# A change to a kernel

A Trainium2 kernel in raw Bass. Each change is traced through the code before it is run; then its result is given, and at the end why.

## The inputs

From the reference program:

~~~python
kernel_name = 'mk_adaln_ffn_d1_seqx_r8_8ae90f'
~~~

The reference program's inputs, by name, type and shape:

~~~text
x: float32 [32, 32, 256]
itok_B_0_6: int32 [32]
L0_cond_W: float32 [256, 256]
L0_cond_A: float32 [8, 16, 256]
L0_cond_Bm: float32 [8, 256, 16]
L0_cond_scalings: float32 [8]
L0_ffn_router_w: float32 [16, 256]
L0_ffn_w_gate: float32 [16, 256, 176]
L0_ffn_w_up: float32 [16, 256, 176]
L0_ffn_w_down: float32 [16, 176, 256]
L0_ffn_sh_gate: float32 [256, 704]
L0_ffn_sh_up: float32 [256, 704]
L0_ffn_sh_down: float32 [704, 256]
L0_ffn_sh_gate_w: float32 [256, 1]
~~~

## The kernel

This version passes the check below. Parts that the changes do not touch are left out, as marked.

~~~python
from contextlib import ExitStack
import concourse.bass as bass
from concourse import mybir
F32 = mybir.dt.float32
F32R = mybir.dt.float32r
I32 = mybir.dt.int32
U32 = mybir.dt.uint32
BF16 = mybir.dt.bfloat16
FP16 = mybir.dt.float16
ALU = mybir.AluOpType
ACT = mybir.ActivationFunctionType
AX_X = mybir.AxisListType.X
P = 128
HALF = 512
TOP_K = 4
def adaln_moe_ffn(nc, x, adapter_idx, cond_w, cond_a, cond_b, scalings, router_w, w_gate, w_up,
                  w_down, sh_gate, sh_up, sh_down, sh_gate_w, out):
    B, T, D = x.shape
    N = B * T
    NT = N // P
    KD = D // P
    NH = N // HALF
    TPH = HALF // P
    NA, RANK, _ = cond_a.shape
    E, _, I = w_gate.shape
    IS = sh_gate.shape[1]
    SF = IS // P
    SR = IS - SF * P
    SHARED = SF + 1
    TILES = (N * TOP_K - E) // P + E
    PAD = P
    ROW = D + E
    IR = I - P
    RING = 4
    LAPS = (TILES - 4 - 3) // RING
    LG = 32
    LOADS = 2
    EL = E // LOADS
    assert NA * RANK == P and 2 * SR == P and NH == 2 and KD == 2 and NT == 8 and 0 < IR <= P
    assert N * TOP_K <= TILES * P and P == 1 << 7 and TILES == RING * LAPS + 7
    BH = B // NH
    x_tok = x.rearrange("b t d -> (b t) d").rearrange("(n p) d -> p n d", p=P)
    out_tok = out.rearrange("b t d -> (b t) d").rearrange("(n p) d -> p n d", p=P)
    h_rows = nc.dram_tensor("h_rows", [N + PAD, ROW], F32, kind="Internal").ap()
    sums = [nc.dram_tensor(f"sums{b}", [N + PAD, D], F32, kind="Internal").ap() for b in range(2)]
    with ExitStack() as ctx:
        def sb(name, shape, dt=F32):
            return ctx.enter_context(nc.sbuf_tensor(name, shape, dt))
        def sem(name):
            return ctx.enter_context(nc.semaphore(name))
# ... lines 51 to 59 left out
        ident = sb("ident", [P, P])
# ... lines 61 to 82 left out
        hit = sb("hit", [P, NT, TOP_K, E])
# ... lines 84 to 89 left out
        before = sb("before", [P, P], BF16)
# ... lines 91 to 95 left out
        tiles_s = sb("tiles_s", [P, E], I32)
        tiles_f = sb("tiles_f", [P, E])
        tiles_b = sb("tiles_b", [P, E, E])
        begin = sb("begin", [P, E])
        end = sb("end", [P, E])
        slot_e = sb("slot_e", [P, NT, E])
        slot_h = sb("slot_h", [P, NT, TOP_K, E])
        slot_k = sb("slot_k", [P, NT, TOP_K])
        slot_i = sb("slot_i", [P, NT, TOP_K], I32)
        lane_i = sb("lane_i", [P, NT, TOP_K], I32)
        tile_i = sb("tile_i", [P, NT, TOP_K], I32)
        lane_f = sb("lane_f", [P, NT, TOP_K])
        tile_f = sb("tile_f", [P, NT, TOP_K])
        lanes = sb("lanes", [P, P], BF16)
        tiles = sb("tiles", [P, TILES])
        token1 = sb("token1", [P, NT])
# ... lines 112 to 118 left out
        outer, ctx = ctx, ExitStack()
# ... lines 120 to 131 left out
        ctx = outer
        lane_hot = sb("lane_hot", [P, NT, TOP_K, P], BF16)
        tile_hot = sb("tile_hot", [P, NT, TOP_K, TILES], FP16)
# ... lines 135 to 137 left out
        ended = sb("ended", [P, TILES, E], BF16)
        gather_id = sb("gather_id", [P, RING], U32)
        add_id = sb("add_id", [P, RING], U32)
        rows = sb("rows", [P, RING, ROW])
        w_e = sb("w_e", [P, 2, E])
        w_slot = sb("w_slot", [P, 2])
        outer, ctx = ctx, ExitStack()
        silu = sb("silu", [P, 2, HALF])
        inner = sb("inner", [P, 2, HALF])
        inner_hi = sb("inner_hi", [P, 2, HALF], F32R)
        inner_lo = sb("inner_lo", [P, 2, HALF], F32R)
        ctx.close()
        ctx = outer
        hgT = sb("hgT", [P, 2, KD, P])
        r_silu = sb("r_silu", [P, 2, I])
        r_inner = sb("r_inner", [P, 2, I])
        innerT = sb("innerT", [P, 2, 2, P])
        y = sb("y", [P, RING, D])
        sharedT = hT
        sum_sb = [hT[:].rearrange("p k n -> p (k n)").rearrange("p (n d) -> p n d", d=D), h_row[:, :, 0:D]]
        acc = [[ctx.enter_context(nc.psum_tensor(f"acc_{o}_{t}", [P, HALF], F32)) for t in range(NH)]
               for o in range(KD)]
        gate_ps = [ctx.enter_context(nc.psum_tensor(f"gate_ps{t}", [P, HALF], F32)) for t in range(NH)]
        up_ps = [ctx.enter_context(nc.psum_tensor(f"up_ps{t}", [P, HALF], F32)) for t in range(NH)]
        wT_ps, abT_ps = gate_ps[0], gate_ps[1]
        routerT_ps = up_ps[0]
        xa_ps = [up_ps[0], up_ps[1]]
        h_ps = acc
        gates_ps = [acc[0][0], acc[0][1]]
        tok_ps = acc[1][0]
        hrow_ps = [acc[0][0], acc[0][1], acc[1][1], acc[1][0]]
        count_ps = gate_ps[0]
        token_ps = gate_ps[0]
        rgu_ps = gate_ps
        hg_ps = up_ps
        innerT_ps = acc[0]
        y_ps = acc[1]
        x_in = [sem(f"x_in{t}") for t in range(NH)]
        cond_in = sem("cond_in")
# ... lines 177 to 180 left out
        pool_step = sem("pool_step")
# ... lines 182 to 209 left out
        hrow_copied = sem("hrow_copied")
        zeros_done = sem("zeros_done")
        picked_done = sem("picked_done")
        count_ready = sem("count_ready")
        count_copied = sem("count_copied")
        tile_f_done = sem("tile_f_done")
        lane_hot_done = sem("lane_hot_done")
        tile_hot_done = sem("tile_hot_done")
        token_ready = sem("token_ready")
        token_done = sem("token_done")
        expert_done = sem("expert_done")
        rows_out = sem("rows_out")
        sums_zero = sem("sums_zero")
# ... lines 223 to 249 left out
        inner_done = sem("inner_done")
        inner_hi_done = sem("inner_hi_done")
        inner_lo_done = sem("inner_lo_done")
        down_done = sem("down_done")
        accT_a = sem("accT_a")
# ... lines 255 to 257 left out
        stored = sem("stored")
        def unit_of(f, t):
            return f * NH + t
        def slot_of(f):
            return f % 2
        def shared_parts(f):
            s = slot_of(f)
            if f < SF:
                cols = slice(f * P, (f + 1) * P)
                gu = [(gu_lo[:, s, g, :, :], gu_hi[:, s, g, :, :], shared_gu[:, g, :, cols]) for g in range(2)]
                return gu, [(dn_lo[:, s, :], dn_hi[:, s, :], shared_d[:, f, :])]
            gu = [(gu_lo[:, s, 0, :, g * SR:(g + 1) * SR], gu_hi[:, s, 0, :, g * SR:(g + 1) * SR],
                   shared_gu[:, g, :, SF * P:IS]) for g in range(2)]
            return gu, [(dn_lo[0:SR, s, :], dn_hi[0:SR, s, :], shared_d[0:SR, SF, :])]
        def tile(j, c):
            return RING * j + c
        def lap(j, c):
            return j + c // RING
        def turn(j, c):
            return (RING // 2) * j + c // 2
        def has(i, before):
            return not isinstance(i, int) or i >= before
        block = ctx.enter_context(nc.Block())
        @block.sync
        def _(sp):
# ... lines 283 to 305 left out
            for b in range(2):
                sp.dma_start(sums[b].rearrange("(n p) d -> p n d", p=P),
                             zeros[:, 0:D].unsqueeze(1).to_broadcast([P, NT + PAD // P, D])).then_inc(sums_zero, 16)
            sp.wait_ge(comb_done, 1)
            sp.wait_ge(hrow_copied, NT // 2)
# ... lines 311 to 324 left out
        def _(pool):
            nc.gpsimd.memset(ident[:], 0.0).then_inc(pool_step, 1)
            pool.wait_ge(pool_step, 1)
            nc.gpsimd.affine_select(out=ident[:], in_=ident[:], compare_op=ALU.not_equal, fill=1.0, base=0,
                                    pattern=[[-1, P]], channel_multiplier=1).then_inc(ident_ready, 1)
            nc.gpsimd.memset(gates_w[:], 0.0).then_inc(gates_w_done, 1)
            nc.gpsimd.iota(part_i[:], pattern=[[0, 1]], base=0, channel_multiplier=1).then_inc(pool_step, 1)
            nc.gpsimd.iota(experts[:], pattern=[[1, E]], base=0, channel_multiplier=0,
                           allow_small_or_imprecise_dtypes=True).then_inc(pool_step, 1)
            nc.gpsimd.memset(zeros[:], 0.0).then_inc(zeros_done, 1)
            nc.gpsimd.memset(before[:], 1.0).then_inc(pool_step, 1)
            nc.gpsimd.memset(ones[:], 1.0).then_inc(pool_step, 1)
            nc.gpsimd.memset(below[:], 1.0).then_inc(pool_step, 1)
            pool.wait_ge(pool_step, 6)
            nc.gpsimd.affine_select(out=before[:], in_=before[:], compare_op=ALU.is_gt, fill=0.0, base=0,
                                    pattern=[[1, P]], channel_multiplier=-1).then_inc(pool_step, 1)
            nc.gpsimd.affine_select(out=below[:], in_=below[:], compare_op=ALU.is_gt, fill=0.0, base=0,
                                    pattern=[[1, E], [-1, E]], channel_multiplier=0).then_inc(pool_step, 1)
            nc.gpsimd.iota(lanes[:], pattern=[[1, P]], base=0, channel_multiplier=0,
                           allow_small_or_imprecise_dtypes=True).then_inc(pool_step, 1)
            nc.gpsimd.iota(tiles[:], pattern=[[1, TILES]], base=0, channel_multiplier=0,
                           allow_small_or_imprecise_dtypes=True).then_inc(pool_step, 1)
            nc.gpsimd.iota(token1[:], pattern=[[P, NT]], base=1, channel_multiplier=1,
                           allow_small_or_imprecise_dtypes=True).then_inc(pool_step, 1)
            nc.gpsimd.iota(empty1[:], pattern=[[0, 1]], base=N + 1, channel_multiplier=1,
                           allow_small_or_imprecise_dtypes=True).then_inc(pool_step, 1)
            def low_parts(f, s, gu, dn):
                pool.wait_ge(wgu_hi_done, f + 1)
                for dst, hi, raw in gu:
                    last = nc.gpsimd.tensor_tensor(dst, raw, hi.bitcast(F32), ALU.subtract)
                last.then_inc(wgu_lo_done, 1)
                pool.wait_ge(wdn_hi_done, f + 1)
                for dst, hi, raw in dn:
                    last = nc.gpsimd.tensor_tensor(dst, raw, hi.bitcast(F32), ALU.subtract)
                last.then_inc(wdn_lo_done, 1)
            for f in range(SHARED):
                low_parts(f, slot_of(f), *shared_parts(f))
                if f in (2, 3):
                    pool.wait_ge(tile_f_done, 1)
                    for n in range((f - 2) * NT // 2, (f - 1) * NT // 2):
                        for k in range(TOP_K):
                            last = nc.gpsimd.tensor_scalar(tile_hot[:, n, k, :], tiles[:], tile_f[:, n, k:k + 1],
                                                           token1[:, n:n + 1], ALU.is_equal, ALU.mult)
                        last.then_inc(tile_hot_done, 1)
            def gather(j, c):
                i, s = tile(j, c), c % RING
                pool.wait_ge(rows_out, 16 * 2)
                pool.wait_ge(gather_id_done, i + 1)
                if has(i, RING):
                    pool.wait_ge(hg_ready, i - (RING - 1))
                    pool.wait_ge(w_done, i - (RING - 1))
                pool.sem_inc(pool_clear, 1)
                nc.gpsimd.indirect_dma_start(rows[:, s, :], None, h_rows,
                                             bass.IndirectOffsetOnAxis(ap=gather_id[:, s:s + 1], axis=0)
                                             ).then_inc(rows_in[s], 16)
            def add(j, c):
                i, s, b = tile(j, c), c % RING, c % 2
                pool.wait_ge(sums_zero, 16 * 2)
                pool.wait_ge(y_copied, i + 1)
                pool.wait_ge(add_id_done, i + 1)
                if has(i, 2):
                    pool.wait_ge(added[b], turn(j, c) * 16)
                pool.sem_inc(pool_clear, 1)
                nc.gpsimd.indirect_dma_start(sums[b], bass.IndirectOffsetOnAxis(ap=add_id[:, s:s + 1], axis=0),
                                             y[:, s, :], None, compute_op=ALU.add).then_inc(added[b], 16)
            behind = 5
            for i in range(2 * RING):
# ... lines 392 to 404 left out
        def _(act):
# ... lines 406 to 409 left out
            act.dma_start(shw_sb[:], sh_gate_w.rearrange("(k p) o -> p k o", p=P),
                          allow_slow_non_contiguous=True).then_inc(small_in, 16)
            act.dma_start(idx_sb[:], adapter_idx.rearrange("(a b) -> a b", a=1).to_broadcast([P, B])).then_inc(small_in, 16)
            act.dma_start(scale_sb[:], scalings.rearrange("(a o) -> a o", o=1).unsqueeze(1)
                          .to_broadcast([NA, RANK, 1]), allow_slow_non_contiguous=True).then_inc(small_in, 16)
            for j, ps in enumerate((wT_ps, abT_ps)):
                act.wait_ge(condT_ready, j + 1)
                nc.scalar.activation(condT_hi[:, 4 * j:4 * j + 4, :].rearrange("p b c -> p (b c)"), ps[:, :],
                                     ACT.Copy).then_inc(cond_hi_done, 1)
            for t in range(NH):
                for k in range(KD):
                    act.wait_ge(xT_ready, t * KD + k + 1)
                    nc.scalar.activation(xT_hi[:, k, t * HALF:(t + 1) * HALF], acc[k][t][:, :],
                                         ACT.Copy).then_inc(x_hi_done, 1)
            act.wait_ge(gates_w_done, 3)
            nc.scalar.activation(gates_hi[:], gates_w[:], ACT.Copy).then_inc(gates_hi_done, 1)
            def high_parts(gu, dn):
                for _, dst, raw in gu:
                    last = nc.scalar.activation(dst, raw, ACT.Copy)
                last.then_inc(wgu_hi_done, 1)
                for _, dst, raw in dn:
                    last = nc.scalar.activation(dst, raw, ACT.Copy)
                last.then_inc(wdn_hi_done, 1)
# ... lines 433 to 443 left out
            for t in range(NH):
                act.wait_ge(gates_ready, t + 1)
                nc.scalar.activation(logitsT[:, t * HALF:(t + 1) * HALF], gates_ps[t][0:LG, :],
                                     ACT.Copy).then_inc(logits_copied, 1)
            def exponentials():
                act.wait_ge(tok_ready, 1)
                nc.scalar.activation(sg[:], tok_ps[:, 0:NT * LG].rearrange("p (n e) -> p n e", e=LG)[:, :, E],
                                     ACT.Tanh, scale=0.5).then_inc(tanh_done, 1)
                act.wait_ge(shifted_done, 1)
                nc.scalar.activation(expd[:], shifted[:], ACT.Exp).then_inc(exp_done, 1)
            def copy_rows():
                for q in range(NT // 2):
                    act.wait_ge(hrow_ready, q + 1)
                    nc.scalar.activation(h_row[:, 2 * q:2 * q + 2, 0:D],
                                         hrow_ps[q][:, :].rearrange("p (n d) -> p n d", d=D),
                                         ACT.Copy).then_inc(hrow_copied, 1)
            def gate_half(f, t, rows=P):
                n = unit_of(f, t)
                act.wait_ge(gate_ready if rows == P else up_ready, n + 1)
                if not (isinstance(n, int) and n < NH):
                    act.wait_ge(inner_done, n - (NH - 1))
                nc.scalar.activation(silu[0:rows, t, :], gate_ps[t][0:rows, :], ACT.Silu).then_inc(silu_done, 1)
            def high_half(f, t, rows=P):
                n = unit_of(f, t)
                act.wait_ge(inner_done, n + 1)
                if not (isinstance(n, int) and n < NH):
                    act.wait_ge(down_done, n - (NH - 1))
                nc.scalar.activation(inner_hi[0:rows, t, :], inner[0:rows, t, :],
                                     ACT.Copy).then_inc(inner_hi_done, 1)
            def chunk(f, parts, rows=P):
                gate_half(f, 0, rows)
                if f == 0:
                    exponentials()
                high_half(f, 0, rows)
                if parts:
                    gu, dn = parts
                    first = isinstance(f, int) and f == 0
                    if not first:
                        act.wait_ge(up_ready, unit_of(f, 0))
                    for _, dst, raw in gu:
                        last = nc.scalar.activation(dst, raw, ACT.Copy)
                    last.then_inc(wgu_hi_done, 1)
                gate_half(f, 1, rows)
                if f == 0:
                    copy_rows()
                if parts:
                    if not first:
                        act.wait_ge(down_done, unit_of(f, 0))
                    for _, dst, raw in dn:
                        last = nc.scalar.activation(dst, raw, ACT.Copy)
                    last.then_inc(wdn_hi_done, 1)
                high_half(f, 1, rows)
            for f in range(SHARED):
                chunk(f, shared_parts(f + 1) if f + 1 < SHARED else None, P if f < SF else SR)
            for t in range(NH):
                act.wait_ge(down_done, unit_of(SHARED - 1, t) + 1)
                nc.scalar.activation(sharedT[:, 0, t * HALF:(t + 1) * HALF], acc[0][t][:, :],
                                     ACT.Copy).then_inc(accT_a, 1)
            def copy_hg(j, c):
                i, b = tile(j, c), c % 2
                act.wait_ge(hg_ready, i + 1)
                if has(i, 2):
                    act.wait_ge(rgu_ready, i - 1)
                nc.scalar.activation(hgT[:, b, :, :].rearrange("p k s -> p (k s)"), hg_ps[b][:, 0:KD * P],
                                     ACT.Copy).then_inc(hg_copied, 1)
            def silu_tile(j, c):
                i, b = tile(j, c), c % 2
                act.wait_ge(rgu_ready, i + 1)
                if has(i, 2):
                    act.wait_ge(r_inner_done, i - 1)
                nc.scalar.activation(r_silu[:, b, :], rgu_ps[b][:, 0:I], ACT.Silu).then_inc(r_silu_done, 1)
            def copy_y(j, c):
                i, s, b = tile(j, c), c % RING, c % 2
                act.wait_ge(y_ready, i + 1)
                if has(i, RING):
                    act.wait_ge(added[b], (turn(j, c) - (RING // 2 - 1)) * 16)
                nc.scalar.activation(y[:, s, :], y_ps[b][:, 0:D], ACT.Copy).then_inc(y_copied, 1)
            def copy_innerT(j, c):
                i, b = tile(j, c), c % 2
                act.wait_ge(innerT_ready, i + 1)
                if has(i, 2):
                    act.wait_ge(y_ready, i - 1)
                nc.scalar.activation(innerT[:, b, 0, :], innerT_ps[b][:, 0:P], ACT.Copy)
                nc.scalar.activation(innerT[0:IR, b, 1, :], innerT_ps[b][0:IR, P:2 * P],
                                     ACT.Copy).then_inc(innerT_copied, 1)
            copy_hg(0, 0)
            for i in range(4):
                silu_tile(0, i)
                copy_hg(0, i + 1)
                if i >= 2:
                    copy_y(0, i - 2)
                if i >= 1:
# ... lines 536 to 552 left out
        def _(dve):
            steps = [0]
            def step(ins):
                steps[0] += 1
                ins.then_inc(dve_step, 1)
                dve.wait_ge(dve_step, steps[0])
# ... lines 559 to 603 left out
            def over_experts(v):
                return v[:].unsqueeze(2).to_broadcast([P, NT, E])
            def softmax():
                tok = tok_ps[:, 0:NT * LG].rearrange("p (n e) -> p n e", e=LG)[:, :, 0:E]
                dve.wait_ge(tok_ready, 1)
                dve.wait_ge(tanh_done, 1)
                step(nc.vector.tensor_reduce(mx[:], tok, AX_X, ALU.max))
                nc.vector.tensor_tensor(shifted[:], tok, over_experts(mx), ALU.subtract).then_inc(shifted_done, 1)
                nc.vector.tensor_scalar(sg[:], sg[:], 0.5, 0.5, ALU.mult, ALU.add).then_inc(sg_done, 1)
                dve.wait_ge(exp_done, 1)
                step(nc.vector.tensor_reduce(den[:], expd[:], AX_X, ALU.add))
                step(nc.vector.reciprocal(rden[:], den[:]))
                step(nc.vector.tensor_tensor(probs[:], expd[:], over_experts(rden), ALU.mult))
            def multiply(f, t, rows=P, up_src=None):
                n = unit_of(f, t)
                dve.wait_ge(up_ready, n + 1)
                dve.wait_ge(silu_done, n + 1)
                if n >= NH:
                    dve.wait_ge(inner_hi_done, n - (NH - 1))
                    dve.wait_ge(inner_lo_done, n - (NH - 1))
                nc.vector.tensor_tensor(inner[0:rows, t, :], up_ps[t][:, :] if up_src is None else up_src,
                                        silu[0:rows, t, :], ALU.mult).then_inc(inner_done, 1)
            def low_part(f, t, rows=P):
                n = unit_of(f, t)
                dve.wait_ge(inner_hi_done, n + 1)
                nc.vector.tensor_tensor(inner_lo[0:rows, t, :], inner[0:rows, t, :],
                                        inner_hi[0:rows, t, :].bitcast(F32),
                                        ALU.subtract).then_inc(inner_lo_done, 1)
            def choose():
                for n in range(NT):
                    last = nc.vector.max(top[:, n, :], probs[:, n, :])
                step(last)
                for n in range(NT):
                    last = nc.vector.max_index(top_i[:, n, :], top[:, n, :], probs[:, n, :])
                step(last)
            def weigh():
                step(nc.vector.tensor_copy(top_f[:], top_i[:]))
                step(nc.vector.tensor_tensor(
                    hit[:], experts[:].unsqueeze(1).unsqueeze(1).to_broadcast([P, NT, TOP_K, E]),
                    top_f[:, :, 0:TOP_K].unsqueeze(3).to_broadcast([P, NT, TOP_K, E]), ALU.is_equal))
                step(nc.vector.tensor_reduce(picked[:], hit[:].rearrange("p n k e -> p n e k"), AX_X, ALU.add))
                nc.vector.tensor_copy(picked_b[:], picked[:]).then_inc(picked_done, 1)
                step(nc.vector.tensor_reduce(topsum[:], top[:, :, 0:TOP_K], AX_X, ALU.add))
                step(nc.vector.tensor_scalar(topsum[:], topsum[:], 1e-9, None, ALU.max))
                step(nc.vector.reciprocal(rtop[:], topsum[:]))
                step(nc.vector.tensor_tensor(kept[:], picked[:], probs[:], ALU.mult))
                nc.vector.tensor_tensor(h_row[:, :, D:ROW], kept[:], over_experts(rtop), ALU.mult).then_inc(comb_done, 1)
            def take_counts():
                dve.wait_ge(count_ready, 1)
                nc.vector.tensor_copy(counts[:], count_ps[:, 0:NT * E + E]).then_inc(count_copied, 1)
                dve.wait_ge(count_copied, 1)
            def place_experts():
# ... lines 656 to 660 left out
                                             ALU.mult))
                step(nc.vector.tensor_reduce(begin[:], tiles_b[:], AX_X, ALU.add))
                step(nc.vector.tensor_tensor(end[:], begin[:], tiles_f[:], ALU.add))
                step(nc.vector.scalar_tensor_tensor(
                    out=slot_e[:], in0=begin[:].unsqueeze(1).to_broadcast([P, NT, E]), scalar=float(P),
                    in1=counts[:, 0:NT * E].rearrange("p (n e) -> p n e", e=E), op0=ALU.mult, op1=ALU.add))
                step(nc.vector.tensor_tensor(slot_h[:], hit[:],
                                             slot_e[:].unsqueeze(2).to_broadcast([P, NT, TOP_K, E]), ALU.mult))
                step(nc.vector.tensor_reduce(slot_k[:], slot_h[:], AX_X, ALU.add))
                step(nc.vector.tensor_copy(slot_i[:], slot_k[:]))
                step(nc.vector.tensor_single_scalar(lane_i[:], slot_i[:], P - 1, ALU.bitwise_and))
                step(nc.vector.tensor_single_scalar(tile_i[:], slot_i[:], P.bit_length() - 1, ALU.arith_shift_right))
                nc.vector.tensor_copy(tile_f[:], tile_i[:]).then_inc(tile_f_done, 1)
                step(nc.vector.tensor_copy(lane_f[:], lane_i[:]))
            def one_hot(tiles_of):
                dve.wait_ge(pool_step, 12)
                for n in tiles_of:
                    for k in range(TOP_K):
                        last = nc.vector.tensor_scalar(lane_hot[:, n, k, :], lanes[:], lane_f[:, n, k:k + 1], None,
                                                       ALU.is_equal)
                    last.then_inc(lane_hot_done, 1)
            def take_tokens():
                dve.wait_ge(token_ready, 1)
                step(nc.vector.tensor_scalar(vacant[:], token_ps[:, 0:TILES], 0.0, empty1[:, 0:1],
                                             ALU.is_equal, ALU.mult))
                nc.vector.scalar_tensor_tensor(out=slot_token[:], in0=token_ps[:, 0:TILES], scalar=-1.0,
                                               in1=vacant[:], op0=ALU.add, op1=ALU.add).then_inc(token_done, 1)
                dve.wait_ge(token_done, 1)
                for i in range(RING):
                    nc.vector.tensor_copy(gather_id[:, i:i + 1], slot_token[:, i:i + 1]).then_inc(gather_id_done, 1)
            def place_tiles():
                number = tiles[:].unsqueeze(2).to_broadcast([P, TILES, E])
                nc.vector.tensor_tensor(begun[:], number, begin[:].unsqueeze(1).to_broadcast([P, TILES, E]), ALU.is_ge)
                step(nc.vector.tensor_tensor(ended[:], number, end[:].unsqueeze(1).to_broadcast([P, TILES, E]),
                                             ALU.is_ge))
                step(nc.vector.tensor_reduce(expert_f[:], ended[0:1, :, :], AX_X, ALU.add))
                nc.vector.tensor_scalar(expert_of[:], expert_f[:], float(E - 1), None, ALU.min).then_inc(expert_done, 1)
                step(nc.vector.tensor_tensor(begun[:], begun[:], ended[:], ALU.subtract))
            between = {(0, 0): [softmax], (0, 1): [choose], (1, 1): [take_counts]}
            behind = {(0, 1): [weigh], (1, 1): [place_experts], (4, 0): [place_tiles], (4, 1): [take_tokens]}
            for f in range(SHARED):
                for t in range(NH):
                    if f < SF:
                        multiply(f, t)
                    else:
                        multiply(f, t, SR, gate_ps[t][SR:2 * SR, :])
                    for work in between.get((f, t), ()):
                        work()
                    if f in (2, 3):
                        q = 2 * unit_of(f - 2, t)
                        one_hot(range(q, q + 1))
                    low_part(f, t, P if f < SF else SR)
                    if f in (2, 3):
                        one_hot(range(q + 1, q + 2))
                    for work in behind.get((f, t), ()):
                        work()
            for t in range(NH):
                dve.wait_ge(down_done, unit_of(SHARED - 1, t) + 1)
                nc.vector.tensor_copy(sharedT[:, 1, t * HALF:(t + 1) * HALF], acc[1][t][:, :]).then_inc(accT_v, 1)
            for n in range(NT):
                dve.wait_ge(outT_ready, n // 2 + 1)
                nc.vector.scalar_tensor_tensor(out=x_sb[:, n, :], in0=hrow_ps[n // 2][:, n % 2 * D:(n % 2 + 1) * D],
                                               scalar=sg[:, n:n + 1], in1=x_sb[:, n, :], op0=ALU.mult,
                                               op1=ALU.add).then_inc(base_done, 1)
            def one(v, i):
                return v[:, bass.ds(i, 1)]
            def weight_slots(j, c):
                i, s, b = tile(j, c), c % RING, c % 2
                dve.wait_ge(rows_in[s], lap(j, c) * 16 + 16)
                nc.vector.tensor_tensor(w_e[:, b, :], rows[:, s, D:ROW],
                                        begun[:, bass.ds(i, 1), :].rearrange("p o e -> p (o e)"),
                                        ALU.mult).then_inc(w_part, 1)
                dve.wait_ge(w_part, i + 1)
                nc.vector.tensor_reduce(w_slot[:, b:b + 1], w_e[:, b, :], AX_X, ALU.add).then_inc(w_done, 1)
                dve.wait_ge(w_done, i + 1)
            def inner_tile(j, c):
                i, b = tile(j, c), c % 2
                dve.wait_ge(r_silu_done, i + 1)
                if has(i, 2):
                    dve.wait_ge(innerT_ready, i - 1)
                nc.vector.scalar_tensor_tensor(out=r_inner[:, b, :], in0=rgu_ps[b][:, I:2 * I],
                                               scalar=w_slot[:, b:b + 1], in1=r_silu[:, b, :],
                                               op0=ALU.mult, op1=ALU.mult).then_inc(r_inner_done, 1)
            def next_gather(j, c):
                i, s = tile(j, c), c % RING
                dve.wait_ge(rows_in[s], lap(j, c) * 16)
                nc.vector.tensor_copy(gather_id[:, s:s + 1], one(slot_token, i)).then_inc(gather_id_done, 1)
            def next_add(j, c):
                i, s, b = tile(j, c), c % RING, c % 2
                if has(i, RING):
                    dve.wait_ge(added[b], (turn(j, c) - (RING // 2 - 1)) * 16)
                nc.vector.tensor_copy(add_id[:, s:s + 1], one(slot_token, i)).then_inc(add_id_done, 1)
            def dve_tile(j, c, following=True):
                weight_slots(j, c)
                if following:
                    next_gather(j, c + RING)
                inner_tile(j, c)
                next_add(j, c)
# ... lines 759 to 765 left out
            for q in range(NT // 2):
                ts = slice(2 * q, 2 * q + 2)
                dve.wait_ge(sum_in[q], 16 * 2)
                nc.vector.tensor_tensor(sum_sb[0][:, ts, :], sum_sb[0][:, ts, :], x_sb[:, ts, :],
                                        ALU.add).then_inc(sum_done, 1)
                dve.wait_ge(sum_done, q + 1)
                nc.vector.tensor_tensor(sum_sb[1][:, ts, :], sum_sb[1][:, ts, :], sum_sb[0][:, ts, :],
                                        ALU.add).then_inc(out_done, 1)
        @block.tensor
        def _(pe):
            def product(dst, pairs, first=True, last=True, begun=None):
                terms = []
                for w_hi, w_lo, m_hi, m_lo in pairs:
                    terms += [(w_hi, m_hi), (w_hi, m_lo), (w_lo, m_hi)]
                for j, (w, m) in enumerate(terms):
                    mm = nc.tensor.matmul(dst, w, m, start=first and j == 0, stop=last and j == len(terms) - 1)
                    if j == 0 and begun is not None:
                        mm.then_inc(begun, 1)
                return mm
            pe.wait_ge(ident_ready, 1)
            pe.wait_ge(cond_in, 16 * (3 + KD))
            for k in range(KD):
                for o in range(KD):
                    mm = nc.tensor.transpose(wT_ps[:, (KD * k + o) * P:(KD * k + o + 1) * P],
                                             cond_w_sb[:, o, k * P:(k + 1) * P], ident[:])
            mm.then_inc(condT_ready, 1)
            for k in range(KD):
# ... lines 793 to 808 left out
            def w_block(k, o):
                return condT_hi[:, KD * k + o, :], condT_lo[:, KD * k + o, :]
            def a_block(k):
                return condT_hi[:, 4 + k, :], condT_lo[:, 4 + k, :]
            def b_block(o):
                return condT_hi[:, 4 + KD + o, :], condT_lo[:, 4 + KD + o, :]
# ... lines 815 to 834 left out
            def transpose_logits():
                pe.wait_ge(logits_copied, NH)
                for n in range(NT):
                    mm = nc.tensor.transpose(tok_ps[:, n * LG:(n + 1) * LG], logitsT[:, n * P:(n + 1) * P],
                                             ident[0:LG, 0:LG])
                mm.then_inc(tok_ready, 1)
            def transpose_h():
                for q in range(NT // 2):
                    if q == NT // 2 - 1:
                        pe.wait_ge(shifted_done, 1)
                    for j in range(2):
                        for k in range(KD):
                            mm = nc.tensor.transpose(hrow_ps[q][:, (j * KD + k) * P:(j * KD + k + 1) * P],
                                                     hT[:, k, (2 * q + j) * P:(2 * q + j + 1) * P], ident[:])
                    mm.then_inc(hrow_ready, 1)
            def gate_up(f, t, s, short=False):
                n = unit_of(f, t)
                cols = slice(t * HALF, (t + 1) * HALF)
                if t == 0:
                    pe.wait_ge(wgu_lo_done, f + 1)
                def operands(g):
                    return [(gu_hi[:, s, g, k, :], gu_lo[:, s, g, k, :], hT_hi[:, k, cols], hT_lo[:, k, cols])
                            for k in range(KD)]
                if n >= NH:
                    pe.wait_ge(inner_done, n - (NH - 1))
                if n < NH:
                    pe.wait_ge(xa_done, NH)
                if short:
                    product(gate_ps[t][:, :], operands(0), begun=gate_ready).then_inc(up_ready, 1)
                    return
                product(gate_ps[t][:, :], operands(0)).then_inc(gate_ready, 1)
                product(up_ps[t][:, :], operands(1)).then_inc(up_ready, 1)
            def down(f, t, s, first=False, last=False, rows=P):
                n = unit_of(f, t)
                if t == 0:
                    pe.wait_ge(wdn_lo_done, f + 1)
                pe.wait_ge(inner_lo_done, n + 1)
                for o in range(KD):
                    w = slice(o * P, (o + 1) * P)
                    mm = product(acc[o][t][:, :], [(dn_hi[0:rows, s, w], dn_lo[0:rows, s, w],
                                                    inner_hi[0:rows, t, :], inner_lo[0:rows, t, :])],
                                 first=first, last=last)
                mm.then_inc(down_done, 1)
            def count():
                pe.wait_ge(picked_done, 1)
                pe.wait_ge(pool_step, 8)
                for n in range(NT - 1):
                    behind = NT - 1 - n
                    nc.tensor.matmul(count_ps[:, (n + 1) * E:NT * E], ones[:],
                                     picked_b[:, n:n + 1, :].to_broadcast([P, behind, E]),
                                     start=n == 0, stop=False, skip_group_check=True)
                nc.tensor.matmul(count_ps[:, 0:NT * E], before[:], picked_b[:].rearrange("p n e -> p (n e)"),
                                 start=False, stop=True, skip_group_check=True)
                for n in range(NT):
                    mm = nc.tensor.matmul(count_ps[:, NT * E:NT * E + E], ones[:], picked_b[:, n, :],
                                          start=n == 0, stop=n == NT - 1, skip_group_check=True)
                mm.then_inc(count_ready, 1)
            def tabulate():
                for n in range(NT):
                    pe.wait_ge(lane_hot_done, n + 1)
                    pe.wait_ge(tile_hot_done, n + 1)
                    for k in range(TOP_K):
                        mm = nc.tensor.matmul(token_ps[:, 0:TILES], lane_hot[:, n, k, :], tile_hot[:, n, k, :],
                                              start=n == 0 and k == 0, stop=n == NT - 1 and k == TOP_K - 1)
                mm.then_inc(token_ready, 1)
            gate_up(0, 0, slot_of(0))
            transpose_logits()
            gate_up(0, 1, slot_of(0))
            transpose_h()
            for f in range(1, SHARED):
                short = f == SF
                rows_f = SR if short else P
                if f == 2:
                    pe.wait_ge(count_copied, 1)
                if f == SF:
                    pe.wait_ge(token_done, 1)
                gate_up(f, 0, slot_of(f), short)
                if f == 1:
                    pe.wait_ge(hrow_copied, NT // 2)
                    down(0, 0, slot_of(0), first=True)
                down(f - 1, 1, slot_of(f - 1), first=f == 1)
                gate_up(f, 1, slot_of(f), short)
                if f in (1, SF - 1):
                    pe.wait_ge(inner_done, unit_of(f, 0) + 1)
                    (count if f == 1 else tabulate)()
                down(f, 0, slot_of(f), last=short, rows=rows_f)
            down(SF, 1, slot_of(SF), last=True, rows=SR)
            def transpose_shared():
                for q in range(NT // 2):
                    pe.wait_ge(accT_a, q // 2 + 1)
                    pe.wait_ge(accT_v, q // 2 + 1)
                    if q == 1:
                        pe.wait_ge(accT_a, NH)
                    for j in range(2):
                        n = 2 * q + j
                        for k in range(KD):
                            mm = nc.tensor.transpose(hrow_ps[q][:, (j * KD + k) * P:(j * KD + k + 1) * P],
                                                     sharedT[:, k, n * P:(n + 1) * P], ident[:])
                    mm.then_inc(outT_ready, 1)
            def transpose_rows(j, c):
                i, s, b = tile(j, c), c % RING, c % 2
                pe.wait_ge(rows_in[s], lap(j, c) * 16 + 16)
                if has(i, 2):
                    pe.wait_ge(hg_copied, i - 1)
                for k in range(KD):
                    mm = nc.tensor.transpose(hg_ps[b][:, k * P:(k + 1) * P], rows[:, s, k * P:(k + 1) * P], ident[:])
                mm.then_inc(hg_ready, 1)
            def expert(i):
                return pe.value_load(expert_of[0:1, bass.ds(i, 1)], min_val=0, max_val=E - 1)
            def gate_up_tile(j, c):
                i, b = tile(j, c), c % 2
                e = expert(i)
                pe.wait_ge(hg_copied, i + 1)
                if has(i, 2):
                    pe.wait_ge(r_inner_done, i - 1)
                for k in range(KD):
                    w = routed_gu[:, k, bass.ds(e, 1), :].rearrange("p o c -> p (o c)")
                    mm = nc.tensor.matmul(rgu_ps[b][:, 0:2 * I], hgT[:, b, k, :], w, start=k == 0, stop=k == KD - 1)
                mm.then_inc(rgu_ready, 1)
            def transpose_inner(j, c):
                i, b = tile(j, c), c % 2
                pe.wait_ge(r_inner_done, i + 1)
                if has(i, 2):
                    pe.wait_ge(innerT_copied, i - 1)
                nc.tensor.transpose(innerT_ps[b][:, 0:P], r_inner[:, b, 0:P], ident[:])
                nc.tensor.transpose(innerT_ps[b][0:IR, P:2 * P], r_inner[:, b, P:I],
                                    ident[:]).then_inc(innerT_ready, 1)
            def down_tile(j, c):
                i, b = tile(j, c), c % 2
                e = expert(i)
                pe.wait_ge(innerT_copied, i + 1)
                if has(i, 2):
                    pe.wait_ge(y_copied, i - 1)
                for q, rows_q in enumerate((P, IR)):
                    w = routed_d[0:rows_q, bass.ds(e, 1), q, :].rearrange("p o d -> p (o d)")
                    mm = nc.tensor.matmul(y_ps[b][:, 0:D], innerT[0:rows_q, b, q, :], w, start=q == 0, stop=q == 1)
                mm.then_inc(y_ready, 1)
            pe.wait_ge(expert_done, 1)
            for q in range(LOADS):
                pe.wait_ge(routed_in[q], 16 * (2 * KD + 2))
            pe.wait_ge(inner_done, unit_of(SF, 1) + 1)
            transpose_rows(0, 0)
            gate_up_tile(0, 0)
            transpose_shared()
            transpose_rows(0, 1)
            for i in range(1, 4):
                gate_up_tile(0, i)
                transpose_rows(0, i + 1)
                if i >= 2:
                    down_tile(0, i - 2)
                if i == 1:
# ... lines 986 to 1002 left out
_INS = ['x', 'itok_B_0_6', 'L0_cond_W', 'L0_cond_A', 'L0_cond_Bm', 'L0_cond_scalings', 'L0_ffn_router_w',
        'L0_ffn_w_gate', 'L0_ffn_w_up', 'L0_ffn_w_down', 'L0_ffn_sh_gate', 'L0_ffn_sh_up', 'L0_ffn_sh_down',
        'L0_ffn_sh_gate_w']
def kernel(**inputs):
# ... lines 1007 to 1012 left out
    for name in _INS:
        a = _np.ascontiguousarray(inputs[name])
        arrays[f"in_{name}_dram"] = a
        args.append(nc.dram_tensor(f"in_{name}_dram", a.shape, _mybir.dt.from_np(a.dtype), kind="ExternalInput").ap())
    out = nc.dram_tensor("out_0_dram", inputs["x"].shape, _mybir.dt.float32, kind="ExternalOutput").ap()
# ... lines 1018 to 1021 left out
~~~

## The check

Each version is built for the chip and then run in the instruction-level simulator with its race detector on. The run must end, and the outputs must be finite and agree with the reference within bounds. A version can fail by a data race, a semaphore race, a deadlock, NaN or inf, wrong values, a read of memory that it has not written, or a refusal by the build. The simulator fills memory that was never written with NaN and refuses most reads of bytes that still belong to an earlier tile.

## Change 1, to the kernel above

~~~diff
--- before.py
+++ after.py
@@ -33,6 +33,8 @@
     IR = I - P
     RING = 4
     LAPS = (TILES - 4 - 3) // RING
+    POOL_HOTS = 4
+    WARM = 13
     LG = 32
     LOADS = 2
     EL = E // LOADS
@@ -99,7 +101,6 @@
         begin = sb("begin", [P, E])
         end = sb("end", [P, E])
         slot_e = sb("slot_e", [P, NT, E])
-        slot_h = sb("slot_h", [P, NT, TOP_K, E])
         slot_k = sb("slot_k", [P, NT, TOP_K])
         slot_i = sb("slot_i", [P, NT, TOP_K], I32)
         lane_i = sb("lane_i", [P, NT, TOP_K], I32)
@@ -141,13 +142,10 @@
         rows = sb("rows", [P, RING, ROW])
         w_e = sb("w_e", [P, 2, E])
         w_slot = sb("w_slot", [P, 2])
-        outer, ctx = ctx, ExitStack()
         silu = sb("silu", [P, 2, HALF])
         inner = sb("inner", [P, 2, HALF])
         inner_hi = sb("inner_hi", [P, 2, HALF], F32R)
         inner_lo = sb("inner_lo", [P, 2, HALF], F32R)
-        ctx.close()
-        ctx = outer
         hgT = sb("hgT", [P, 2, KD, P])
         r_silu = sb("r_silu", [P, 2, I])
         r_inner = sb("r_inner", [P, 2, I])
@@ -167,7 +165,7 @@
         tok_ps = acc[1][0]
         hrow_ps = [acc[0][0], acc[0][1], acc[1][1], acc[1][0]]
         count_ps = gate_ps[0]
-        token_ps = gate_ps[0]
+        token_ps = gate_ps[1]
         rgu_ps = gate_ps
         hg_ps = up_ps
         innerT_ps = acc[0]
@@ -213,7 +211,8 @@
         count_ready = sem("count_ready")
         count_copied = sem("count_copied")
         tile_f_done = sem("tile_f_done")
-        lane_hot_done = sem("lane_hot_done")
+        ended_done = sem("ended_done")
+        hot_done = sem("hot_done")
         tile_hot_done = sem("tile_hot_done")
         token_ready = sem("token_ready")
         token_done = sem("token_done")
@@ -357,15 +356,18 @@
                 for dst, hi, raw in dn:
                     last = nc.gpsimd.tensor_tensor(dst, raw, hi.bitcast(F32), ALU.subtract)
                 last.then_inc(wdn_lo_done, 1)
+            def tile_hots(tiles_of):
+                pool.wait_ge(tile_f_done, 1)
+                for n in tiles_of:
+                    for k in range(TOP_K):
+                        last = nc.gpsimd.tensor_scalar(tile_hot[:, n, k, :], tiles[:], tile_f[:, n, k:k + 1],
+                                                       token1[:, n:n + 1], ALU.is_equal, ALU.mult)
+                    last.then_inc(tile_hot_done, 1)
+            hots_at = {3: range(0, 1), 4: range(1, 3), 5: range(3, POOL_HOTS)}
             for f in range(SHARED):
+                if f in hots_at:
+                    tile_hots(hots_at[f])
                 low_parts(f, slot_of(f), *shared_parts(f))
-                if f in (2, 3):
-                    pool.wait_ge(tile_f_done, 1)
-                    for n in range((f - 2) * NT // 2, (f - 1) * NT // 2):
-                        for k in range(TOP_K):
-                            last = nc.gpsimd.tensor_scalar(tile_hot[:, n, k, :], tiles[:], tile_f[:, n, k:k + 1],
-                                                           token1[:, n:n + 1], ALU.is_equal, ALU.mult)
-                        last.then_inc(tile_hot_done, 1)
             def gather(j, c):
                 i, s = tile(j, c), c % RING
                 pool.wait_ge(rows_out, 16 * 2)
@@ -493,12 +495,6 @@
                         last = nc.scalar.activation(dst, raw, ACT.Copy)
                     last.then_inc(wdn_hi_done, 1)
                 high_half(f, 1, rows)
-            for f in range(SHARED):
-                chunk(f, shared_parts(f + 1) if f + 1 < SHARED else None, P if f < SF else SR)
-            for t in range(NH):
-                act.wait_ge(down_done, unit_of(SHARED - 1, t) + 1)
-                nc.scalar.activation(sharedT[:, 0, t * HALF:(t + 1) * HALF], acc[0][t][:, :],
-                                     ACT.Copy).then_inc(accT_a, 1)
             def copy_hg(j, c):
                 i, b = tile(j, c), c % 2
                 act.wait_ge(hg_ready, i + 1)
@@ -506,6 +502,13 @@
                     act.wait_ge(rgu_ready, i - 1)
                 nc.scalar.activation(hgT[:, b, :, :].rearrange("p k s -> p (k s)"), hg_ps[b][:, 0:KD * P],
                                      ACT.Copy).then_inc(hg_copied, 1)
+            for f in range(SHARED):
+                chunk(f, shared_parts(f + 1) if f + 1 < SHARED else None, P if f < SF else SR)
+            copy_hg(0, 0)
+            for t in range(NH):
+                act.wait_ge(down_done, unit_of(SHARED - 1, t) + 1)
+                nc.scalar.activation(sharedT[:, 0, t * HALF:(t + 1) * HALF], acc[0][t][:, :],
+                                     ACT.Copy).then_inc(accT_a, 1)
             def silu_tile(j, c):
                 i, b = tile(j, c), c % 2
                 act.wait_ge(rgu_ready, i + 1)
@@ -526,7 +529,6 @@
                 nc.scalar.activation(innerT[:, b, 0, :], innerT_ps[b][:, 0:P], ACT.Copy)
                 nc.scalar.activation(innerT[0:IR, b, 1, :], innerT_ps[b][0:IR, P:2 * P],
                                      ACT.Copy).then_inc(innerT_copied, 1)
-            copy_hg(0, 0)
             for i in range(4):
                 silu_tile(0, i)
                 copy_hg(0, i + 1)
@@ -664,21 +666,23 @@
                 step(nc.vector.scalar_tensor_tensor(
                     out=slot_e[:], in0=begin[:].unsqueeze(1).to_broadcast([P, NT, E]), scalar=float(P),
                     in1=counts[:, 0:NT * E].rearrange("p (n e) -> p n e", e=E), op0=ALU.mult, op1=ALU.add))
-                step(nc.vector.tensor_tensor(slot_h[:], hit[:],
+                step(nc.vector.tensor_tensor(hit[:], hit[:],
                                              slot_e[:].unsqueeze(2).to_broadcast([P, NT, TOP_K, E]), ALU.mult))
-                step(nc.vector.tensor_reduce(slot_k[:], slot_h[:], AX_X, ALU.add))
+                step(nc.vector.tensor_reduce(slot_k[:], hit[:], AX_X, ALU.add))
                 step(nc.vector.tensor_copy(slot_i[:], slot_k[:]))
                 step(nc.vector.tensor_single_scalar(lane_i[:], slot_i[:], P - 1, ALU.bitwise_and))
                 step(nc.vector.tensor_single_scalar(tile_i[:], slot_i[:], P.bit_length() - 1, ALU.arith_shift_right))
                 nc.vector.tensor_copy(tile_f[:], tile_i[:]).then_inc(tile_f_done, 1)
                 step(nc.vector.tensor_copy(lane_f[:], lane_i[:]))
-            def one_hot(tiles_of):
+            def one_hot(n):
                 dve.wait_ge(pool_step, 12)
-                for n in tiles_of:
-                    for k in range(TOP_K):
-                        last = nc.vector.tensor_scalar(lane_hot[:, n, k, :], lanes[:], lane_f[:, n, k:k + 1], None,
-                                                       ALU.is_equal)
-                    last.then_inc(lane_hot_done, 1)
+                for k in range(TOP_K):
+                    last = nc.vector.tensor_scalar(lane_hot[:, n, k, :], lanes[:], lane_f[:, n, k:k + 1], None,
+                                                   ALU.is_equal)
+                    if n >= POOL_HOTS:
+                        last = nc.vector.tensor_scalar(tile_hot[:, n, k, :], tiles[:], tile_f[:, n, k:k + 1],
+                                                       token1[:, n:n + 1], ALU.is_equal, ALU.mult)
+                last.then_inc(hot_done, 1)
             def take_tokens():
                 dve.wait_ge(token_ready, 1)
                 step(nc.vector.tensor_scalar(vacant[:], token_ps[:, 0:TILES], 0.0, empty1[:, 0:1],
@@ -688,16 +692,18 @@
                 dve.wait_ge(token_done, 1)
                 for i in range(RING):
                     nc.vector.tensor_copy(gather_id[:, i:i + 1], slot_token[:, i:i + 1]).then_inc(gather_id_done, 1)
-            def place_tiles():
+            def begun_ended():
                 number = tiles[:].unsqueeze(2).to_broadcast([P, TILES, E])
                 nc.vector.tensor_tensor(begun[:], number, begin[:].unsqueeze(1).to_broadcast([P, TILES, E]), ALU.is_ge)
-                step(nc.vector.tensor_tensor(ended[:], number, end[:].unsqueeze(1).to_broadcast([P, TILES, E]),
-                                             ALU.is_ge))
+                nc.vector.tensor_tensor(ended[:], number, end[:].unsqueeze(1).to_broadcast([P, TILES, E]),
+                                        ALU.is_ge).then_inc(ended_done, 1)
+            def place_tiles():
+                dve.wait_ge(ended_done, 1)
                 step(nc.vector.tensor_reduce(expert_f[:], ended[0:1, :, :], AX_X, ALU.add))
                 nc.vector.tensor_scalar(expert_of[:], expert_f[:], float(E - 1), None, ALU.min).then_inc(expert_done, 1)
                 step(nc.vector.tensor_tensor(begun[:], begun[:], ended[:], ALU.subtract))
-            between = {(0, 0): [softmax], (0, 1): [choose], (1, 1): [take_counts]}
-            behind = {(0, 1): [weigh], (1, 1): [place_experts], (4, 0): [place_tiles], (4, 1): [take_tokens]}
+            between = {(0, 0): [softmax], (0, 1): [choose], (1, 1): [take_counts], (4, 0): [begun_ended]}
+            behind = {(0, 1): [weigh], (1, 1): [place_experts], (3, 1): [take_tokens], (4, 0): [place_tiles]}
             for f in range(SHARED):
                 for t in range(NH):
                     if f < SF:
@@ -707,11 +713,10 @@
                     for work in between.get((f, t), ()):
                         work()
                     if f in (2, 3):
-                        q = 2 * unit_of(f - 2, t)
-                        one_hot(range(q, q + 1))
+                        one_hot(unit_of(f - 2, t))
                     low_part(f, t, P if f < SF else SR)
                     if f in (2, 3):
-                        one_hot(range(q + 1, q + 2))
+                        one_hot(unit_of(f, t))
                     for work in behind.get((f, t), ()):
                         work()
             for t in range(NH):
@@ -783,6 +788,8 @@
                         mm.then_inc(begun, 1)
                 return mm
             pe.wait_ge(ident_ready, 1)
+            for _ in range(WARM):
+                nc.tensor.matmul(up_ps[1][:, 0:P], ident[:], ident[:], start=True, stop=True)
             pe.wait_ge(cond_in, 16 * (3 + KD))
             for k in range(KD):
                 for o in range(KD):
@@ -891,8 +898,9 @@
                 mm.then_inc(count_ready, 1)
             def tabulate():
                 for n in range(NT):
-                    pe.wait_ge(lane_hot_done, n + 1)
-                    pe.wait_ge(tile_hot_done, n + 1)
+                    pe.wait_ge(hot_done, n + 1)
+                    if n < POOL_HOTS:
+                        pe.wait_ge(tile_hot_done, n + 1)
                     for k in range(TOP_K):
                         mm = nc.tensor.matmul(token_ps[:, 0:TILES], lane_hot[:, n, k, :], tile_hot[:, n, k, :],
                                               start=n == 0 and k == 0, stop=n == NT - 1 and k == TOP_K - 1)
@@ -906,19 +914,22 @@
                 rows_f = SR if short else P
                 if f == 2:
                     pe.wait_ge(count_copied, 1)
-                if f == SF:
-                    pe.wait_ge(token_done, 1)
                 gate_up(f, 0, slot_of(f), short)
+                if f == SF - 1:
+                    pe.wait_ge(inner_done, unit_of(f, 0))
+                    tabulate()
                 if f == 1:
                     pe.wait_ge(hrow_copied, NT // 2)
                     down(0, 0, slot_of(0), first=True)
                 down(f - 1, 1, slot_of(f - 1), first=f == 1)
+                if f == SF - 1:
+                    pe.wait_ge(token_done, 1)
                 gate_up(f, 1, slot_of(f), short)
-                if f in (1, SF - 1):
+                if f == 1:
                     pe.wait_ge(inner_done, unit_of(f, 0) + 1)
-                    (count if f == 1 else tabulate)()
-                down(f, 0, slot_of(f), last=short, rows=rows_f)
-            down(SF, 1, slot_of(SF), last=True, rows=SR)
+                    count()
+                if not short:
+                    down(f, 0, slot_of(f))
             def transpose_shared():
                 for q in range(NT // 2):
                     pe.wait_ge(accT_a, q // 2 + 1)
@@ -945,6 +956,8 @@
                 i, b = tile(j, c), c % 2
                 e = expert(i)
                 pe.wait_ge(hg_copied, i + 1)
+                if isinstance(i, int) and i < 2:
+                    pe.wait_ge(inner_done, unit_of(SF, i) + 1)
                 if has(i, 2):
                     pe.wait_ge(r_inner_done, i - 1)
                 for k in range(KD):
@@ -972,11 +985,12 @@
             pe.wait_ge(expert_done, 1)
             for q in range(LOADS):
                 pe.wait_ge(routed_in[q], 16 * (2 * KD + 2))
-            pe.wait_ge(inner_done, unit_of(SF, 1) + 1)
             transpose_rows(0, 0)
+            down(SF, 0, slot_of(SF), last=True, rows=SR)
             gate_up_tile(0, 0)
+            down(SF, 1, slot_of(SF), last=True, rows=SR)
+            transpose_rows(0, 1)
             transpose_shared()
-            transpose_rows(0, 1)
             for i in range(1, 4):
                 gate_up_tile(0, i)
                 transpose_rows(0, i + 1)
~~~

### Trace

1. Hunks in order.
 - Constants `POOL_HOTS = 4` and `WARM = 13`.
 - `slot_h` is dropped.
 - The nested stack around `silu`, `inner`, `inner_hi`, `inner_lo` is dropped, so `hgT` and the routed buffers no longer share their bytes.
 - `token_ps` moves from `gate_ps[0]` to `gate_ps[1]`.
 - Semaphores: `lane_hot_done` goes; `ended_done` and `hot_done` come.
 - Pool: `tile_hots` for tiles 0, 1-2 and 3, ahead of `low_parts` 3, 4 and 5.
 - ACT: `copy_hg(0, 0)` moves ahead of the `sharedT` copies.
 - DVE: `hit` multiplied in place; `one_hot(n)` makes `lane_hot` and, for n >= 4, `tile_hot`; `begun_ended` split off; `take_tokens` moved to (3, 1); one-hot order changed.
 - PE: 13 warm matmuls into `up_ps[1]`; `tabulate` waits on `hot_done` and, for n < 4, on `tile_hot_done`; it moves ahead of `gate_up(f, 1)`; the `token_done` wait moves; the `down(SF, ..)` calls and `transpose_rows(0, 1)` move; `gate_up_tile` gains an `inner_done` wait for i < 2 in place of the removed one.

2. Sizes. NH = 2, NT = 8, TOP_K = 4. Old `tabulate` ran at f = SF - 1 after `inner_done` of (SF - 1, 0), the old `take_tokens` stood at DVE step (4, 1), and PE waited `token_done` at f = SF. SF = 4 or SF = 6 would have blocked that passing order, so SF = 5 and SHARED = 6. `hots_at` keys 3, 4, 5 are all reached, giving `tile_hot_done` a final value of 4.

3. Space. The four buffers take 4 x 2 x 512 x 4 = 16384 bytes per partition and no longer share bytes with `hgT` and the routed buffers; `slot_h` gives back 128 x E bytes. The other allocations are left out, so no total can be formed.

4. Warm matmuls. They read `ident` after `pe.wait_ge(ident_ready, 1)` and write 128 columns of `up_ps[1]`. The next printed uses of that bank are later PE products with their own start, so nothing reads the warm result in the printed lines. The operands are SBUF fp32 and the output is fp32 PSUM, which is legal.

5. `hit` in place. Output and in0 are the same access pattern, element for element. The earlier reader, `picked`, was closed by `step`. The reduce that follows comes after `step` too. Closed.

6. `token_ps = gate_ps[1]`. Before `tabulate`, PE runs `pe.wait_ge(inner_done, unit_of(f, 0))`, with f = 4: inner_done >= 8. The eighth increment is `multiply(3, 1)`, which waited `silu_done` 8, so ACT had finished reading `gate_ps[1]` for (3, 1). The next writer of that bank, `gate_up(4, 1)`, comes after `pe.wait_ge(token_done, 1)`, so DVE has finished reading. The bank is clean.

7. Does `take_tokens` at (3, 1) block the ring? DVE waits `token_ready`. PE needs `wgu_lo_done` 5 for `gate_up(4, 0)`, inner_done 8, eight `hot_done` and four `tile_hot_done`. Pool's fourth comes after `low_parts(4)`, which needs `wdn_hi_done` 5, from ACT's `chunk(3, ..)` after `down_done` 6, that is `down(2, 1)`. PE issued that at f = 3. None of this needs DVE beyond (3, 1). No cycle.

8. `hot_done` counts. DVE calls `one_hot(unit_of(f - 2, t))` after `multiply`, and `one_hot(unit_of(f, t))` after `low_part`.
 (2, 0): tiles 0, 4, giving counts 1, 2.
 (2, 1): tiles 1, 5, counts 3, 4.
 (3, 0): tiles 2, 6, counts 5, 6.
 (3, 1): tiles 3, 7, counts 7, 8.
 The old code made them in order 0 to 7.

9. The reader goes `for n in range(NT): pe.wait_ge(hot_done, n + 1)`. Is tile n written once the count is n + 1?
 n = 0: count 1, tile 0, matches.
 n = 1: count 2 covers tiles 0 and 4 only; tile 1 is count 3.
 n = 2: count 3; tile 2 is count 5.
 n = 3: count 4; tile 3 is count 7.
 n = 4: count 5 covers tile 4. n = 5: count 6 covers tile 5 (count 4). n = 6: count 7 covers tile 6 (count 6). n = 7: count 8 covers all.
 Tiles 1, 2 and 3 are not covered by their own wait.

10. Can another wait close them? PE passed inner_done >= 8, and `multiply(3, 1)` sits on DVE behind tiles 0, 4, 1, 5, 2, 6. The Trainium skill calls the Vector queue strict FIFO and says an instruction starts after the pipe of the one before has emptied, apart from overlap at the tail; that plausibly orders tiles 1 and 2. Tile 3 is issued after `multiply(3, 1)`:
 `multiply(f, t)` then `one_hot(unit_of(f - 2, t))`.
 When inner_done reaches 8 the count is already 6, so the wait for 4 at n = 3 holds nothing back.

11. Does `tile_hot_done >= 4` at n = 3 order it? Pool's chain is `low_parts(4)`, fed by ACT's `wdn_hi_done` 5, issued in `chunk(3, ..)` after `gate_half(3, 1)` and before `high_half(3, 1)`. `gate_half(3, 1)` waits `up_ready` 8 and `inner_done` 7. Nothing there follows DVE's `one_hot(3)`. It may make PE later in time, but it carries no edge from the writes of `lane_hot[:, 3, k, :]`. So PE's four matmuls with `lane_hot[:, 3, k, :]` and DVE's four writes are unordered. The count that would order them, 7, is waited for only at n = 6.

12. Remaining places. `begun_ended` and `place_tiles`: `ended_done` is waited before `ended` is read. Tail on PE: `transpose_rows(0, 0)` writes `up_ps[0]`, last read by `multiply(4, 0)`, and `gate_up(5, 0)` waited inner_done 9. For `up_ps[1]`, `gate_up(5, 1)` waited 10. `gate_up_tile(0, 0)` and `(0, 1)` write `gate_ps` after inner_done 11 and 12, which follow the silu reads. ACT's `copy_hg(0, 0)` waits `hg_ready` 1, raised before `down(5, 0)`, so no wait runs in a circle. `transpose_shared` keeps its accT waits.

13. Weighing. Space and deadlock show no fault in the printed lines. The fault met first is the unordered pair on `lane_hot[:, 3]`: PE waits for 4 of `hot_done` while tile 3 is the seventh. In a given run the values may come out right because Pool's fourth tile is late, but the missing edge holds on every schedule. The forecast is that the race detector reports a data race between the DVE writes and the PE reads of `lane_hot`.

Verdict before the run: it fails with a data race (chance of passing: 8 in 100).

### Result

The version failed with a data race.

~~~text
RaceCondition: Single-core race (core 0)
READ(lane_hot) without proper synchronization with prior op WRITE(lane_hot) which is DVE instruction #123, but this READ is only synchronized with DVE instructions through #122.
Prior Instruction I-984 : DVE TensorScalarPtr wait:S[pool_step]>=12 out=[dt.bfloat16@lane_hot_set+1536:[[4096, 128], [1, 128]]] in=[dt.bfloat16@lanes_set:[[128, 128], [1, 128]], dt.float32@lane_f_set+12:[[32, 128], [1, 1]]] op0=AluOpType.is_equal reverse0=False op1=AluOpType.bypass reverse1=False apply_transpose=False is_tensor_scalar_addr=False is_scalar_tensor_tensor=False is_tensor_tensor_scan=False negate_second_output=False 
Current Instruction I-1706 :  PE Matmult wait:S[tile_hot_done]>=4 out=[dt.float32@gate_ps1_set:[[512, 128], [1, 47]]] in=[dt.float16@tile_hot_set+564:[[1504, 128], [1, 47]], dt.bfloat16@lane_hot_set+1536:[[4096, 128], [1, 128]]] start_tensor_calc=False stop_tensor_calc=False tile_size=(128, 128) tile_position=(0, 0) 
  Fi
~~~

## Trying a fix

Steps 9 to 11 found this: DVE #123 writes `lane_hot` offset 1536, 3 x 512, so n = 3, k = 0; the PE read is covered through #122. `tabulate` must read in writing order, so n = 3 waits for `hot_done` 7. Message cut at "Fi".

~~~diff
--- before.py
+++ after.py
@@ -898,11 +898,12 @@
                 mm.then_inc(count_ready, 1)
             def tabulate():
-                for n in range(NT):
-                    pe.wait_ge(hot_done, n + 1)
+                for m in range(NT):
+                    n = m // 2 + m % 2 * (NT // 2)
+                    pe.wait_ge(hot_done, m + 1)
                     if n < POOL_HOTS:
                         pe.wait_ge(tile_hot_done, n + 1)
                     for k in range(TOP_K):
                         mm = nc.tensor.matmul(token_ps[:, 0:TILES], lane_hot[:, n, k, :], tile_hot[:, n, k, :],
-                                              start=n == 0 and k == 0, stop=n == NT - 1 and k == TOP_K - 1)
+                                              start=m == 0 and k == 0, stop=m == NT - 1 and k == TOP_K - 1)
                 mm.then_inc(token_ready, 1)
             gate_up(0, 0, slot_of(0))
~~~

The reader now takes tiles 0, 4, 1, 5, 2, 6, 3, 7 at counts 1 to 8, so each is written before its matmuls. Pool's waits still rise 1 to 4. The start and stop flags stay on the first and last matmul, and the sums are whole numbers, exact in any order. DVE reaches count 8 without needing the later PE work, so no cycle appears. A second race in the moved tail or in left-out lines is the remaining risk. Chance of passing: 86 in 100.

The patched version passed the check.

The patched version passed; it was not run on a chip. The run confirms that the `lane_hot` race is gone and that no other fault shows. The patch cures the fault: the reader follows the writing order, and no wait was added. No hunk of the change is undone. `tabulate` now repeats the order set by DVE's `one_hot` calls, so the two places must be changed together. The try's word "must" is too strong: with the reader's old order kept, a wait for `hot_done` 7 at n = 3 would order tile 3 as well.

## Why change 1 failed

The deciding rule comes from the code and the message: a count covers only the increments made by then and what is ordered before them, so where one engine makes the items one after another and raises one semaphore behind each, a wait on that semaphore covers an item by itself only if its count is at least the one that the item raises. Before the change `range(q, q + 1)` and `range(q + 1, q + 2)` kept DVE at 0 to 7, the order of `tabulate`. The Trainium skill's architecture overview says engines synchronize only through semaphores, so a chip could read stale `lane_hot` too; how often is not run.

The trace in hindsight. The forecast was right. Step 9 decided it, comparing the wait for 4 at n = 3 with tile 3's place as seventh; steps 10 and 11 then excluded the other waits.

Step 11 is false in one place: "`gate_half(3, 1)` waits `up_ready` 8 and `inner_done` 7". With `rows == P` it waits `gate_ready` 8, and `n - (NH - 1)` is 7 - 1 = 6, so `inner_done` 6. Its conclusion stands, since neither follows `one_hot(3)`.

The failing run settles step 10's doubt: the checker stopped at tile 3, so the reads of tiles 1 and 2 before it were ordered. Step 3's space total rested on left-out lines; the change was built and reached the race detector. The patched version passed with the other hunks in place, which agrees with steps 4 to 7 and 12 finding no fault there.

To carry over. When a change reorders the producers behind one counting semaphore, list which item raises each count and compare it with the count that each reader waits for. Where the reader's count is lower, a wait on another semaphore replaces it only if the increment waited for is itself ordered after the item's write: `inner_done` 8 did this for tiles 1 and 2, but `tile_hot_done` 4 did not for tile 3.
